# A change to a kernel

A Trainium2 kernel in Tile for eight cores. Each change is traced through the code before it is run; then its result is given, and at the end why.

## The inputs

From the reference program:

~~~python
kernel_name = 'mk_pixart_resid_d1_seqx_r4_2f8f26'
~~~

The reference program's inputs, by name, type and shape, before any split over the cores:

~~~text
x: bfloat16 [2, 1024, 256]
ctx_1024: bfloat16 [2, 154, 256]
condB_tau: bfloat16 [2]
fside_BxS2_0: bfloat16 [2, 154]
L0_xcond_Wq: bfloat16 [256, 256]
L0_xcond_bq: bfloat16 [256]
L0_xcond_Wk: bfloat16 [256, 256]
L0_xcond_bk: bfloat16 [256]
L0_xcond_Wv: bfloat16 [256, 256]
L0_xcond_bv: bfloat16 [256]
L0_xcond_Wo: bfloat16 [256, 256]
L0_xcond_bo: bfloat16 [256]
L0_ffn_router_w: bfloat16 [256, 8]
L0_ffn_router_b: bfloat16 [8]
L0_ffn_w1: bfloat16 [8, 256, 2048]
L0_ffn_b1: bfloat16 [8, 2048]
L0_ffn_w2: bfloat16 [8, 1024, 256]
L0_ffn_b2: bfloat16 [8, 256]
~~~

## The kernel

This version passes the check below.

~~~python
import numpy as np
from concourse import mybir
import concourse.bass as bass
BF = mybir.dt.bfloat16
F32 = mybir.dt.float32
I32 = mybir.dt.int32
U32 = mybir.dt.uint32
F16 = mybir.dt.float16
ALU = mybir.AluOpType
ACTF = mybir.ActivationFunctionType
AX = mybir.AxisListType
S = 154
SP = 160
CAP = 96
NSLOT = 8 * CAP
NWARM = 7
NFILL = 28
def input_shard_spec():
    return {"x": (None, ("core_a", "core_b", "hbm"), None)}
def kernel(tc, ins, outs):
    nc = tc.nc
    out = outs[0]
    x = ins["x"]
    V, A, T, G = nc.vector, nc.scalar, nc.tensor, nc.gpsimd
    with tc.sbuf_pool(name="cst", bufs=1) as cp, tc.sbuf_pool(name="wts", bufs=1) as wp, \
            tc.sbuf_pool(name="wk", bufs=2) as kp, \
            tc.psum_pool(name="ps", bufs=2) as pp:
        def tile_c(shape, dt, name):
            return cp.tile(shape, dt, name=name)
        class Chain:
            def __init__(self):
                self.prev = None
            def __call__(self, *a, **k):
                i = T.matmul(*a, skip_group_check=True, **k)
                if self.prev is not None:
                    tc.add_manual_dep(i.ins, self.prev.ins.name,
                                      mybir.DependencyInfo(mybir.DependencyClass.NoSync,
                                                           mybir.DependencyReason.DATA), reason="bank order")
                self.prev = i
        def after(i, j):
            tc.add_manual_dep(i.ins, j.ins.name,
                              mybir.DependencyInfo(mybir.DependencyClass.NoSync, mybir.DependencyReason.DATA),
                              reason="engine order")
        A.preload_act_table_set("natural_log_exp_and_others")
        ones = tile_c([128, 128], BF, "ones")
        V.memset(ones[:], 1.0)
        ident = tile_c([128, 128], BF, "ident")
        G.memset(ident[:], 1.0)
        G.affine_select(out=ident[:], in_=ident[:], compare_op=ALU.is_equal, fill=0.0, base=0,
                        pattern=[[-1, 128]], channel_multiplier=1)
        warm = pp.tile([128, 512], F32, name="warm", tag="sc3", bufs=1)
        for i in range(NWARM):
            T.matmul(warm[:], ones[:], ones[:].unsqueeze(1).to_broadcast([128, 4, 128]), start=True, stop=True)
        x_sb = tile_c([128, 2, 256], BF, "x_sb")
        ctx_sb = tile_c([128, 2, 256], BF, "ctx_sb")
        ctxr_sb = tile_c([26, 2, 256], BF, "ctxr_sb")
        wnat = {nm: tile_c([128, 2, 256], BF, "n" + nm) for nm in ("Wk", "Wq", "Wv", "Wo")}
        def wload(q, nm):
            q.dma_start(out=wnat[nm][:], in_=ins["L0_xcond_" + nm][:].rearrange("(j p) d -> p j d", p=128))
        taucol = tile_c([128, 2], BF, "taucol")
        drow2 = tile_c([128, 2, S], BF, "drow2")
        V.memset(drow2[:].rearrange("p b s -> p (b s)").bitcast(I32), 0x3F803F80)
        rw_sb = tile_c([128, 2, 8], BF, "rw_sb")
        nc.sync.dma_start(out=x_sb[:], in_=x[:].rearrange("b p d -> p b d"))
        nc.sync.dma_start(out=ctx_sb[:], in_=ins["ctx_1024"][:, 0:128, :].rearrange("b p d -> p b d"))
        wload(nc.sync, "Wk")
        nc.sync.dma_start(out=ctxr_sb[:], in_=ins["ctx_1024"][:, 128:154, :].rearrange("b p d -> p b d"))
        nc.sync.dma_start(out=taucol[:], in_=ins["condB_tau"][:].rearrange("(o b) -> o b", o=1).to_broadcast([128, 2]))
        wload(nc.sync, "Wq")
        wload(nc.sync, "Wv")
        wload(nc.sync, "Wo")
        nc.sync.dma_start(out=rw_sb[:], in_=ins["L0_ffn_router_w"][:].rearrange("(k p) e -> p k e", p=128))
        pidx = np.arange(128)
        cf = np.zeros((128, 32), np.float32)
        cf[:, 0] = 0.25 * (pidx % 32 < 16)
        cf[:, 1] = 0.25 * (pidx % 32 == 16) + 1.0 * (pidx % 32 == 17)
        for h in range(4):
            cf[:, 2 + h] = (pidx // 32 == h)
            cf[:, 6 + h] = (pidx // 32 == h) * (pidx % 32 < 26)
        cf[:, 10:18] = np.arange(8)[None, :]
        cf[:, 18] = 1e-5
        cf[:, 19] = (pidx % 32 == 16)
        cf[:, 20] = (pidx % 32 < 16)
        cst = tile_c([128, 32], F32, "cst")
        hmask = cst[:, 2:6]
        hones = cst[:, 6:10]
        brow = tile_c([128, 4, 256], BF, "brow")
        rbrow = tile_c([1, 8], BF, "rbrow")
        b1n = tile_c([128, 128], BF, "b1n")
        b2_sb = tile_c([8, 256], BF, "b2_sb")
        V.memset(brow[:, 3, :].bitcast(F32), 0.0)
        def rowload(i, nm):
            nc.gpsimd.dma_start(out=brow[0:1, i, :], in_=ins["L0_xcond_" + nm][:].rearrange("(o d) -> o d", o=1))
        nc.gpsimd.dma_start(out=drow2[0:1], in_=ins["fside_BxS2_0"][:].rearrange("(o b) s -> o b s", o=1))
        rowload(0, "bq")
        nc.gpsimd.dma_start(out=cst[:], in_=nc.inline_tensor(cf, name="cst_table")[:])
        rowload(2, "bv")
        rowload(3, "bo")
        nc.gpsimd.dma_start(out=rbrow[:], in_=ins["L0_ffn_router_b"][:].rearrange("(o e) -> o e", o=1))
        nc.gpsimd.dma_start(out=b1n[:], in_=ins["L0_ffn_b1"][:].rearrange("e (m c) -> (e m) c", c=128))
        nc.gpsimd.dma_start(out=b2_sb[:], in_=ins["L0_ffn_b2"][:])
        w1t, w2t = [], []
        for e in range(8):
            t1 = wp.tile([128, 2, 2048], BF, name=f"w1_{e}")
            t2 = wp.tile([128, 8, 256], BF, name=f"w2_{e}")
            w1v = ins["L0_ffn_w1"][e].rearrange("(k p) f -> p k f", p=128)
            w2v = ins["L0_ffn_w2"][e].rearrange("(k p) f -> p k f", p=128)
            n1 = 4 if e < 3 else 2
            fw = 4096 // n1
            for c in range(n1):
                k, f0 = (c * fw) // 2048, (c * fw) % 2048
                nc.sync.dma_start(out=t1[:, k, f0:f0 + fw], in_=w1v[:, k, f0:f0 + fw])
            n2 = 2 if e < 3 else 4 if e == 7 else 1
            for c in range(n2):
                k8 = 8 // n2
                nc.sync.dma_start(out=t2[:, c * k8:(c + 1) * k8], in_=w2v[:, c * k8:(c + 1) * k8])
            w1t.append(t1)
            w2t.append(t2)
        TWk = tile_c([128, 2, 16, 32], BF, "TWk")
        TWq = tile_c([128, 2, 16, 32], BF, "TWq")
        ctxR4 = tile_c([128, 2, 2, 4, 32], BF, "ctxR4")
        Kr = tile_c([128, 2, 4, 4, 32], BF, "Kr")
        qrow = tile_c([128, 16, 32], BF, "qrow")
        krow = tile_c([128, 16, 32], BF, "krow")
        trow = tile_c([128, 2, 128], BF, "trow")
        e0 = tile_c([128, 128], BF, "e0")
        epsc = tile_c([128, 1], F32, "epsc")
        Vp = tile_c([128, 2, 16, 17], BF, "Vp")
        x1 = tile_c([128, 2, 256], F32, "x1")
        def zero(t, *dims):
            V.memset(t[:].rearrange(*dims).bitcast(F32), 0.0)
        V.memset(epsc[:], 1e-5)
        zero(TWk, "p k h e -> p (k h e)")
        zero(TWq, "p k h e -> p (k h e)")
        st1 = tile_c([128, 2, 6], F32, "st1")
        mv1 = tile_c([128, 2, 2], F32, "mv1")
        rs1 = tile_c([128, 2], F32, "rs1")
        for b in range(2):
            V.bn_stats(st1[:, b], x_sb[:, b])
            V.bn_aggr(mv1[:, b], st1[:, b])
        A.activation(rs1[:], mv1[:, :, 1], ACTF.Ln, bias=epsc[:])
        A.activation(rs1[:], rs1[:], ACTF.Exp, scale=-0.5)
        V.scalar_tensor_tensor(rs1[:], rs1[:], 0.25, taucol[:], op0=ALU.mult, op1=ALU.mult)
        zero(krow, "p h e -> p (h e)")
        V.memset(krow[0:2, :, 17:18], -1.0)
        V.memset(krow[0:1, :, 17:18], 0.0)
        V.memset(krow[0:1, :, 16:17], 1.0)
        zero(qrow, "p h e -> p (h e)")
        V.memset(qrow[0:2, :, 16:17], 1.0)
        V.memset(qrow[0:1, :, 16:17], 0.0)
        V.memset(trow[:].rearrange("p b n -> p (b n)").bitcast(I32), 0x3E803E80)
        V.tensor_scalar(trow[0:1], taucol[0:1].unsqueeze(2).to_broadcast([1, 2, 128]), 0.25, None, op0=ALU.mult)
        A.activation(Kr[:].rearrange("p b t h s -> p (b t) (h s)"), ones[:].unsqueeze(1).to_broadcast([128, 8, 128]),
                     ACTF.Copy, scale=0.0)
        A.activation(ctxR4[:].rearrange("p k b h s -> p (k b) (h s)"),
                     ones[:].unsqueeze(1).to_broadcast([128, 4, 128]), ACTF.Copy, scale=0.0)
        zero(e0, "p n -> p n")
        V.memset(e0[0:1], 1.0)
        V.memset(Vp[:, :, :, 16:17], 1.0)
        tri = tile_c([128, 128], BF, "tri")
        G.memset(tri[:], 1.0)
        G.affine_select(out=tri[:], in_=tri[:], compare_op=ALU.is_gt, fill=0.0, base=0,
                        pattern=[[1, 128]], channel_multiplier=-1)
        iota = tile_c([128, 1024], F16, "iota")
        G.iota(iota[:], pattern=[[1, 1024]], base=0, channel_multiplier=0,
               allow_small_or_imprecise_dtypes=True)
        def pe_T(dst_ps, src, k_rows=128):
            T.transpose(dst_ps, src, ident[0:k_rows, 0:k_rows])
        def wtrans(nm):
            ps = pp.tile([128, 2, 256], BF, name="psT", tag="tp")
            for k in range(2):
                for j in range(2):
                    pe_T(ps[:, k, j * 128:(j + 1) * 128], wnat[nm][:, j, k * 128:(k + 1) * 128])
            return ps
        ctxT = tile_c([128, 2, 2, S], BF, "ctxT")
        ps = pp.tile([128, 2, 2, 256], BF, name="psT", tag="tp")
        for b in range(2):
            for k in range(2):
                pe_T(ps[:, k, b, 0:128], ctx_sb[:, b, k * 128:(k + 1) * 128])
        for b in range(2):
            for k in range(2):
                pe_T(ps[:, k, b, 128:154], ctxr_sb[:, b, k * 128:(k + 1) * 128], 26)
        A.copy(ctxT[:].rearrange("p k b s -> p (k b) s"), ps[:, :, :, 0:S].rearrange("p k b s -> p (k b) s"))
        for k in range(2):
            G.tensor_copy(ctxR4[:, k, :, :, 0:26],
                          ctxT[:, k, :, 128:154].unsqueeze(2).to_broadcast([128, 2, 4, 26]))
        ps = wtrans("Wk")
        V.tensor_copy(TWk[:, :, :, 0:16], ps[:].rearrange("p k (h e) -> p k h e", e=16))
        xn = tile_c([128, 2, 256], BF, "xn")
        xnT = tile_c([128, 2, 256], BF, "xnT")
        for b in range(2):
            V.tensor_scalar(xn[:, b], x_sb[:, b], mv1[:, b, 0:1], rs1[:, b:b + 1], op0=ALU.subtract, op1=ALU.mult)
        V.tensor_copy(qrow[0:1, :, 0:16], brow[0:1, 0, :].rearrange("o (h e) -> o h e", e=16))
        ps = wtrans("Wq")
        A.copy(TWq[:, :, :, 0:16], ps[:].rearrange("p k (h e) -> p k h e", e=16))
        ps = pp.tile([128, 2, 256], BF, name="psT", tag="tp")
        for b in range(2):
            for k in range(2):
                pe_T(ps[:, k, b * 128:(b + 1) * 128], xn[:, b, k * 128:(k + 1) * 128])
        V.tensor_copy(xnT[:], ps[:])
        Kp = tile_c([128, 4, 2, S], BF, "Kp")
        Qa = tile_c([128, 4, 256], BF, "Qa")
        for t in range(4):
            ps = pp.tile([128, 2, S], F32, name="psK", tag=f"sc{t}", bufs=1)
            ch = Chain()
            for k in range(2):
                ch(ps[:], TWk[:, k].rearrange("p h e -> p (h e)")[:, t * 128:(t + 1) * 128],
                   ctxT[:, k], start=(k == 0), stop=False)
            ch(ps[:], krow[:].rearrange("p h e -> p (h e)")[:, t * 128:(t + 1) * 128], drow2[:],
               start=False, stop=True)
            A.copy(Kp[:, t], ps[:])
            G.tensor_tensor(Kr[:, :, t, :, 0:26],
                            Kp[:, t, :, 128:154].unsqueeze(2).to_broadcast([128, 2, 4, 26]),
                            hmask.unsqueeze(1).unsqueeze(3).to_broadcast([128, 2, 4, 26]), op=ALU.mult)
        for t in range(4):
            qps = pp.tile([128, 256], F32, name="psQ", tag="mm")
            ch = Chain()
            for k in range(2):
                ch(qps[:], TWq[:, k].rearrange("p h e -> p (h e)")[:, t * 128:(t + 1) * 128],
                   xnT[:, k, :], start=(k == 0), stop=False)
            ch(qps[:], qrow[:].rearrange("p h e -> p (h e)")[:, t * 128:(t + 1) * 128],
               trow[:].rearrange("p b n -> p (b n)"), start=False, stop=True)
            if t % 2 == 0:
                V.tensor_copy(Qa[:, t], qps[:])
            else:
                A.copy(Qa[:, t], qps[:])
        def score_mms(b, Q):
            psr = pp.tile([128, 4, 128], F32, name="psr", tag="mm")
            psm = [pp.tile([128, 4, 128], F32, name="psm", tag=f"sc{h}", bufs=1) for h in range(4)]
            for t in range(4):
                for h in range(4):
                    T.matmul(psm[h][:, t, :], Kp[h * 32:(h + 1) * 32, t, b, 0:128],
                             Q[h * 32:(h + 1) * 32, t, :],
                             start=True, stop=True, tile_position=(h * 32, 0))
            for t in range(4):
                T.matmul(psr[:, t, :], Kr[:, b, t].rearrange("p h s -> p (h s)"), Q[:, t, :],
                         start=True, stop=True)
            pm = kp.tile([128, 4, 4, 128], BF, name="pm")
            pr = kp.tile([128, 4, 128], BF, name="pr")
            for h in range(4):
                A.activation(pm[:, h], psm[h][:], ACTF.Exp)
            A.activation(pr[:], psr[:], ACTF.Exp)
            return pm, pr
        ps_b = [score_mms(0, Qa[:, :, 0:128])]
        Vr = tile_c([128, 2, 4, 4, 17], BF, "Vr")
        WvT = tile_c([128, 2, 256], BF, "WvT")
        WoT = tile_c([128, 2, 272], BF, "WoT")
        ps = wtrans("Wv")
        V.tensor_copy(WvT[:], ps[:])
        G.tensor_copy(Vr[:, :, :, :, 16].rearrange("p b t h -> p (b t) h"),
                      hones.unsqueeze(1).to_broadcast([128, 8, 4]))
        for b in range(2):
            ps = pp.tile([128, 512], F32, name="psV", tag="tp")
            ch = Chain()
            for k in range(2):
                ch(ps[:, 0:256], ctxT[:, k, b, 0:128], WvT[:, k], start=(k == 0), stop=(k == 1))
            for k in range(2):
                ch(ps[:, 256:512], ctxR4[:, k, b].rearrange("p h s -> p (h s)"), WvT[:, k],
                   start=(k == 0), stop=(k == 1))
            V.tensor_copy(Vp[:, b, :, 0:16], ps[:, 0:256].rearrange("p (h e) -> p h e", e=16))
            V.tensor_tensor(Vr[:, b, :, :, 0:16],
                            ps[:, 256:512].rearrange("p (t h e) -> p t h e", h=4, e=16),
                            hones.unsqueeze(1).unsqueeze(3).to_broadcast([128, 4, 4, 16]), op=ALU.mult)
        ps = wtrans("Wo")
        V.tensor_copy(WoT[:, :, 0:256], ps[:])
        ps = pp.tile([128, 2, 8], F32, name="psrw", tag="tp")
        ch = Chain()
        for k in range(2):
            ch(ps[:, 0], ones[:, 0:128], rw_sb[:, k], start=(k == 0), stop=(k == 1))
        ch(ps[:, 1], ones[0:1, 0:128], rbrow[:], start=False, stop=True)
        rwb = tile_c([128, 2, 8], F32, "rwb")
        V.tensor_copy(rwb[:], ps[:])
        rwf = tile_c([128, 2, 8], F32, "rwf")
        rwc = tile_c([128, 2, 2, 8], BF, "rwc")
        for k in range(2):
            V.scalar_tensor_tensor(rwf[:, k], rwb[:, 0], -1.0 / 256, rw_sb[:, k], op0=ALU.mult, op1=ALU.add)
        V.tensor_copy(rwc[:, 0], rwf[:])
        V.tensor_tensor(rwc[:, 1], rwf[:], rwc[:, 0], op=ALU.subtract)
        ps = pp.tile([128, 2, 8], F32, name="pswr", tag="tp")
        ch = Chain()
        for m in range(2):
            for j in range(2):
                for i in range(2):
                    ch(ps[:, m], wnat["Wo"][:, j, m * 128:(m + 1) * 128], rwc[:, i, j],
                       start=(m == 0 and j == 0 and i == 0), stop=(j == 1 and i == 1))
        wrf = tile_c([128, 2, 8], F32, "wrf")
        V.tensor_copy(wrf[:], ps[:])
        V.tensor_copy(WoT[:, :, 256:264], wrf[:])
        V.tensor_tensor(WoT[:, :, 264:272], wrf[:], WoT[:, :, 256:264], op=ALU.subtract)
        ps = pp.tile([128, 4], F32, name="psb", tag="tp")
        ch = Chain()
        for i in range(2):
            for k in range(2):
                ch(ps[:, 2 * i + k:2 * i + k + 1], brow[0:1, 2 + i, k * 128:(k + 1) * 128], ones[0:1, 0:1],
                   start=(i == 0 and k == 0), stop=True)
        bcol = tile_c([128, 4], BF, "bcol")
        V.tensor_copy(bcol[:], ps[:])
        bcb = tile_c([128, 4, 128], BF, "bcb")
        G.tensor_copy(bcb[:], bcol[:].unsqueeze(2).to_broadcast([128, 4, 128]))
        xT = tile_c([128, 2, 256], BF, "xT")
        ps = pp.tile([128, 2, 256], BF, name="psT", tag="tp")
        for b in range(2):
            for k in range(2):
                pe_T(ps[:, k, b * 128:(b + 1) * 128], x_sb[:, b, k * 128:(k + 1) * 128])
        V.tensor_copy(xT[:], ps[:])
        ps = pp.tile([128, 128], BF, name="psT", tag="tp")
        pe_T(ps[:], b1n[:])
        b1T = tile_c([128, 8, 16], F32, "b1T")
        V.tensor_copy(b1T[:].rearrange("p e m -> p (e m)"), ps[:])
        ps_b.append(score_mms(1, Qa[:, :, 128:256]))
        OT = tile_c([128, 2, 256], BF, "OT")
        xn2b = tile_c([128, 2, 256], BF, "xn2b")
        ixf = tile_c([128, 2], F32, "ixf")
        Mh = tile_c([128, 2, 8], BF, "Mh")
        ix8 = tile_c([128, 2, 8], U32, "ix8")
        pos0 = tile_c([128, 2], F32, "pos0")
        iot8 = tile_c([128, 8], U32, "iot8")
        capo = tile_c([1, 2, 8], BF, "capo")
        V.tensor_copy(iot8[:], cst[:, 10:18])
        V.tensor_scalar(capo[:], cst[0:1, 10:18].unsqueeze(1).to_broadcast([1, 2, 8]), float(CAP), None, op0=ALU.mult)
        rs = tile_c([128, 2, 16], F32, "rsum")
        rk = tile_c([128, 2], F32, "rk")
        SelT = tile_c([128, 8, 2, 128], BF, "SelT")
        MhT = tile_c([8, 2, 128], BF, "MhT")
        ysl = tile_c([128, 8, 256], BF, "ysl")
        fin = tile_c([128, 2, 256], BF, "fin")
        def attend(b, pm, pr):
            po = pp.tile([128, 16, 17], F32, name="po", tag="mm")
            ch = Chain()
            for h in range(4):
                for t in range(4):
                    ch(po[:, 4 * t + h, :], pm[:, h, t, :], Vp[:, b, 4 * t + h, :],
                       start=(t == 0 and h == 0), stop=False)
            for t in range(4):
                ch(po[:, 4 * t:4 * t + 4, :].rearrange("p h e -> p (h e)"), pr[:, t, :],
                   Vr[:, b, t].rearrange("p h e -> p (h e)"), start=False, stop=(t == 3))
            V.reciprocal(rs[:, b], po[:, :, 16])
            on = kp.tile([128, 16, 16], BF, name="on")
            V.tensor_tensor(on[:], po[:, :, 0:16], rs[:, b].unsqueeze(2).to_broadcast([128, 16, 16]), op=ALU.mult)
            pt = pp.tile([128, 2, 128], BF, name="pt", tag="tp")
            for k in range(2):
                pe_T(pt[:, k], on[:].rearrange("p h e -> p (h e)")[:, k * 128:(k + 1) * 128])
            V.tensor_copy(OT[:, :, b * 128:(b + 1) * 128], pt[:])
            px = pp.tile([128, 264], F32, name="px", tag=f"sc{b}", bufs=1)
            ch = Chain()
            lgc = px[:, 256:264]
            ch(px[:, 0:256], ident[:], x_sb[:, b], start=True, stop=False)
            ch(px[:, 0:256], e0[:], brow[:, 3, :], start=False, stop=False)
            for k in range(2):
                ch(px[:], bcb[:, k], WoT[:, k, 0:264], start=False, stop=False)
                ch(lgc, bcb[:, k], WoT[:, k, 264:272], start=False, stop=False)
                for i in range(2):
                    ch(lgc, xT[:, k, b * 128:(b + 1) * 128], rwc[:, i, k], start=False, stop=False)
                    ch(lgc, bcb[:, 2 + k], rwc[:, i, k], start=False, stop=False)
            for k in range(2):
                ch(px[:], OT[:, k, b * 128:(b + 1) * 128], WoT[:, k, 0:264], start=False, stop=False)
            for k in range(2):
                ch(lgc, OT[:, k, b * 128:(b + 1) * 128], WoT[:, k, 264:272], start=False, stop=(k == 1))
            st = kp.tile([128, 6], F32, name="st2")
            mv = kp.tile([128, 2], F32, name="mv2")
            rs2 = kp.tile([128, 1], F32, name="rs2")
            nmr = kp.tile([128, 1], F32, name="nmr")
            V.bn_stats(st[:], px[:, 0:256])
            V.bn_aggr(mv[:], st[:])
            A.activation(rs2[:], mv[:, 1:2], ACTF.Ln, bias=epsc[:])
            A.activation(rs2[:], rs2[:], ACTF.Exp, scale=-0.5)
            lg = kp.tile([128, 8], F32, name="lg")
            mx8 = kp.tile([128, 8], F32, name="mx8")
            V.scalar_tensor_tensor(lg[:], lgc, rs2[:], rwb[:, 1], op0=ALU.mult, op1=ALU.add)
            V.max(mx8[:], lg[:])
            V.max_index(ix8[:, b], mx8[:], lg[:])
            V.tensor_tensor(Mh[:, b], iot8[:], ix8[:, b, 0:1].to_broadcast([128, 8]), op=ALU.is_equal)
            V.tensor_scalar(nmr[:], mv[:, 0:1], rs2[:], -1.0, op0=ALU.mult, op1=ALU.mult)
            xa = A.activation(xn2b[:, b], px[:, 0:256], ACTF.Identity, scale=rs2[:], bias=nmr[:])
            return px, xa, ch.prev
        def ranks():
            pk = pp.tile([128, 2, 8], F32, name="pk", tag="mm")
            ch = Chain()
            ch(pk[:].rearrange("p b e -> p (b e)"), ones[0:1, 0:128], capo[:].rearrange("p b e -> p (b e)"),
               start=True, stop=False)
            ch(pk[:, 0], tri[:], Mh[:, 0], start=False, stop=True)
            ch(pk[:, 1], ones[:, 0:128], Mh[:, 0], start=False, stop=False)
            ch(pk[:, 1], tri[:], Mh[:, 1], start=False, stop=True)
            rt = kp.tile([128, 2, 8], F32, name="rt")
            for b in range(2):
                V.scalar_tensor_tensor(rt[:, b], pk[:, b], 0.0, Mh[:, b], op0=ALU.add, op1=ALU.mult,
                                       accum_out=pos0[:, b:b + 1])
        def rank_only():
            G.tensor_copy(ixf[:], ix8[:, :, 0])
            G.tensor_scalar(rk[:], ixf[:], -float(CAP), None, op0=ALU.mult)
            G.tensor_tensor(rk[:], rk[:], pos0[:], op=ALU.add)
        def dispatch(cap, pos):
            ns = 8 * cap
            NH = ns // 2
            Sel = kp.tile([128, 2, ns], BF, name=f"Sel{cap}", bufs=1)
            for c in range(2):
                for b in range(2):
                    last = V.tensor_scalar(Sel[:, b, c * NH:(c + 1) * NH], iota[:, c * NH:(c + 1) * NH],
                                           pos[:, b:b + 1], None, op0=ALU.is_equal)
            Xg = kp.tile([128, 2, ns], BF, name=f"Xg{cap}", bufs=1)
            for c in range(2):
                for m in range(2):
                    pg = pp.tile([128, NH], F32, name="pg", **(dict(tag=f"sc{2 + m}", bufs=1) if c else dict(tag="mm")))
                    for b in range(2):
                        T.matmul(pg[:], xn2b[:, b, m * 128:(m + 1) * 128], Sel[:, b, c * NH:(c + 1) * NH],
                                 start=(b == 0), stop=(b == 1))
                    if m == 0:
                        V.tensor_copy(Xg[:, m, c * NH:(c + 1) * NH], pg[:])
                    else:
                        A.copy(Xg[:, m, c * NH:(c + 1) * NH], pg[:])
            return Sel, Xg, last
        def later_round(cap, r):
            pos = kp.tile([128, 2], F32, name="pos")
            neg = kp.tile([128, 2], F32, name="neg")
            if r:
                V.tensor_scalar(rk[:], rk[:], -float(cap), None, op0=ALU.add)
            V.tensor_scalar(neg[:], rk[:], 0.0, 8192.0, op0=ALU.is_lt, op1=ALU.mult)
            V.tensor_scalar(pos[:], rk[:], float(cap), 8192.0, op0=ALU.is_ge, op1=ALU.mult)
            V.tensor_tensor(pos[:], pos[:], rk[:], op=ALU.add)
            V.tensor_tensor(pos[:], pos[:], neg[:], op=ALU.add)
            V.scalar_tensor_tensor(pos[:], ixf[:], float(cap), pos[:], op0=ALU.mult, op1=ALU.add)
            return pos
        def slot_major(cap, Sel):
            for e2 in range(4):
                pt = pp.tile([128, 4, 128], BF, name="pst2", tag="tp")
                for i in range(2):
                    for b in range(2):
                        e = 2 * e2 + i
                        pe_T(pt[0:cap, 2 * i + b, :], Sel[:, b, e * cap:(e + 1) * cap])
                V.tensor_copy(SelT[0:cap, 2 * e2:2 * e2 + 2].rearrange("p e b n -> p (e b) n"), pt[0:cap])
            pt = pp.tile([8, 2, 128], BF, name="pst3", tag="tp")
            for b in range(2):
                pe_T(pt[:, b], Mh[:, b])
            V.tensor_copy(MhT[:], pt[:])
        def experts(cap, Sel, Xg, b2, last):
            fin_ps = pp.tile([128, 2, 256], F32, name="finps", bufs=1, tag="sc0")
            fch = Chain()
            for e in range(8):
                act = kp.tile([128, 8, cap], BF, name=f"act{cap}")
                for half in range(2):
                    pa = pp.tile([128, 4, cap], F32, name="pa", tag="mm")
                    pgt = pp.tile([128, 4, cap], F32, name="pgt", tag="tp")
                    for i in range(4):
                        m = half * 4 + i
                        for k in range(2):
                            T.matmul(pgt[:, i], w1t[e][:, k, 1024 + m * 128:1024 + (m + 1) * 128],
                                     Xg[:, k, e * cap:(e + 1) * cap], start=(k == 0), stop=(k == 1))
                        for k in range(2):
                            T.matmul(pa[:, i], w1t[e][:, k, m * 128:(m + 1) * 128],
                                     Xg[:, k, e * cap:(e + 1) * cap], start=(k == 0), stop=(k == 1))
                    sg = kp.tile([128, 4, cap], BF, name=f"sg{cap}")
                    for i in range(4):
                        m = half * 4 + i
                        A.activation(sg[:, i], pgt[:, i], ACTF.Sigmoid, bias=b1T[:, e, 8 + m:9 + m])
                    for i in range(4):
                        m = half * 4 + i
                        V.scalar_tensor_tensor(act[:, m], pa[:, i], b1T[:, e, m:m + 1], sg[:, i],
                                               op0=ALU.add, op1=ALU.mult)
                if e == 0:
                    slot_major(cap, Sel)
                py = pp.tile([128, 256], F32, name="py", tag=f"sc{1 + e % 2}", bufs=1)
                for m in range(8):
                    T.matmul(py[0:cap], act[:, m], w2t[e][:, m], start=(m == 0), stop=(m == 7))
                A.copy(ysl[0:cap, e], py[0:cap])
                for b in range(2):
                    fch(fin_ps[:, b], SelT[0:cap, e, b], ysl[0:cap, e], start=(e == 0 and b == 0),
                        stop=(not b2 and e == 7))
            if b2:
                for b in range(2):
                    fch(fin_ps[:, b], MhT[:, b], b2_sb[:], start=False, stop=(b == 1))
            for b in range(2):
                V.tensor_tensor(fin[:, b] if last else x1[:, b], fin_ps[:, b], x1[:, b], op=ALU.add)
        def exact_scores(b):
            Qf = kp.tile([128, 4, 128], BF, name="Qf", bufs=1)
            Mx = kp.tile([128, 16, 32], BF, name="Mxf", bufs=1)
            V.memset(Mx[:], 0.0)
            for t in range(4):
                s1 = [pp.tile([128, S], F32, name="s1", tag=f"sc{h}", bufs=1) for h in range(4)]
                for h in range(4):
                    T.matmul(s1[h][:], Qa[h * 32:(h + 1) * 32, t, b * 128:(b + 1) * 128],
                             Kp[h * 32:(h + 1) * 32, t, b, :],
                             start=True, stop=True, tile_position=(h * 32, 0))
                for h in range(4):
                    V.tensor_reduce(out=Mx[:, 4 * t + h, 17:18], in_=s1[h][:], axis=AX.X, op=ALU.max)
            pmx = pp.tile([128, 4, 128], BF, name="pmx", tag="tp")
            for t in range(4):
                pe_T(pmx[:, t], Mx[:, 4 * t:4 * t + 4, :].rearrange("p h e -> p (h e)"))
            V.tensor_tensor(Qf[:], pmx[:], Qa[:, :, b * 128:(b + 1) * 128], op=ALU.add)
            return score_mms(b, Qf[:])
        pxs, xas, lasts = zip(*[attend(b, *ps_b[b]) for b in range(2)])
        after(A.preload_act_table_set("sigmoid_and_others"), xas[1])
        warm = pp.tile([128, 256], F32, name="warm", tag="tp")
        for i in range(NFILL):
            after(T.matmul(warm[:], ident[:], x_sb[:, 0], start=True, stop=True), lasts[0])
        ranks()
        Sel, Xg, last = dispatch(CAP, pos0)
        for b in range(2):
            after(V.tensor_copy(x1[:, b], pxs[b][:, 0:256]), last)
        rank_only()
        okm = tile_c([128, 32], F32, "okm")
        okm2 = tile_c([128, 32], F32, "okm2")
        bad = tile_c([128, 4], F32, "bad")
        G.tensor_scalar(okm[:], rs[:].rearrange("p b h -> p (b h)"), 1e-20, None, op0=ALU.is_ge)
        G.tensor_scalar(okm2[:], rs[:].rearrange("p b h -> p (b h)"), 1e20, None, op0=ALU.is_le)
        G.tensor_tensor(okm[:], okm[:], okm2[:], op=ALU.mult)
        V.tensor_reduce(out=bad[:, 0:1], in_=okm[:], axis=AX.X, op=ALU.min)
        V.tensor_scalar(bad[:, 1:3], rk[:], float(CAP), None, op0=ALU.is_ge)
        badb = tile_c([128, 2], BF, "badb")
        V.tensor_scalar(badb[:, 0:1], bad[:, 0:1], -1.0, 1.0, op0=ALU.mult, op1=ALU.add)
        V.tensor_tensor(badb[:, 1:2], bad[:, 1:2], bad[:, 2:3], op=ALU.add)
        pfl = pp.tile([1, 2], F32, name="pfl", tag="mm")
        T.matmul(pfl[:], ones[:, 0:1], badb[:], start=True, stop=True)
        fli = tile_c([1, 1], I32, "fli")
        flf = tile_c([1, 1], F32, "flf")
        V.tensor_reduce(out=flf[:], in_=pfl[:], axis=AX.X, op=ALU.add)
        V.tensor_copy(fli[:], flf[:])
        flag = nc.values_load(fli[0:1, 0:1], min_val=0, max_val=1024)
        experts(CAP, Sel, Xg, True, True)
        with tc.If(flag > 0, preferred_fallthrough_block=False):
            for b in range(2):
                px, _, _ = attend(b, *exact_scores(b))
                V.tensor_copy(x1[:, b], px[:, 0:256])
            ranks()
            rank_only()
            for r in range(2):
                pos = later_round(128, r)
                Sel, Xg, _ = dispatch(128, pos)
                experts(128, Sel, Xg, r == 0, r == 1)
        every = tile_c([128, 2, 8, 256], BF, "every")
        with tc.collective(replica_groups=[list(range(8))], shared_outs=[every[:]], sems=2) as cc:
            for b in range(2):
                cc.remote_dma_broadcast_einops(every[:, b], fin[:, b], remote_sem=cc.sems[b],
                                               repeat="R p f -> S p R f")
            for b in range(2):
                cc.wait_inc(cc.sems[b], 16, acquire=[every[:, b]])
        for b in range(2):
            (nc.sync if b == 0 else nc.scalar).dma_start(
                out=out[b].rearrange("(r p) d -> p r d", p=128), in_=every[:, b])
~~~

## The check

Each version is built for the chip and then run in the instruction-level simulator with its race detector on. The run must end, and the outputs must be finite and agree with the reference within bounds. A version can fail by a data race, a semaphore race, a deadlock, NaN or inf, wrong values, a read of memory that it has not written, or a refusal by the build. The simulator fills memory that was never written with NaN and refuses most reads of bytes that still belong to an earlier tile. Tile gives a tile its slot at its first write; tiles of one tag take their slots in the order in which the code first writes them, while other ready work may be reordered; a deadlock over slots is found when the kernel is built.

## Change 1, to the kernel above

~~~diff
--- before.py
+++ after.py
@@ -432,7 +432,9 @@
             for b in range(2):
                 pe_T(pt[:, b], Mh[:, b])
             V.tensor_copy(MhT[:], pt[:])
-        def experts(cap, Sel, Xg, b2, last):
+        def experts(cap, Sel, Xg, b2, last, ext=None):
+            def cols(ap, e):
+                return ap if ext is None else ap.shape_from_register(ext[e])
             fin_ps = pp.tile([128, 2, 256], F32, name="finps", bufs=1, tag="sc0")
             fch = Chain()
             for e in range(8):
@@ -443,11 +445,11 @@
                     for i in range(4):
                         m = half * 4 + i
                         for k in range(2):
-                            T.matmul(pgt[:, i], w1t[e][:, k, 1024 + m * 128:1024 + (m + 1) * 128],
-                                     Xg[:, k, e * cap:(e + 1) * cap], start=(k == 0), stop=(k == 1))
+                            T.matmul(cols(pgt[:, i], e), w1t[e][:, k, 1024 + m * 128:1024 + (m + 1) * 128],
+                                     cols(Xg[:, k, e * cap:(e + 1) * cap], e), start=(k == 0), stop=(k == 1))
                         for k in range(2):
-                            T.matmul(pa[:, i], w1t[e][:, k, m * 128:(m + 1) * 128],
-                                     Xg[:, k, e * cap:(e + 1) * cap], start=(k == 0), stop=(k == 1))
+                            T.matmul(cols(pa[:, i], e), w1t[e][:, k, m * 128:(m + 1) * 128],
+                                     cols(Xg[:, k, e * cap:(e + 1) * cap], e), start=(k == 0), stop=(k == 1))
                     sg = kp.tile([128, 4, cap], BF, name=f"sg{cap}")
                     for i in range(4):
                         m = half * 4 + i
@@ -493,7 +495,19 @@
         for i in range(NFILL):
             after(T.matmul(warm[:], ident[:], x_sb[:, 0], start=True, stop=True), lasts[0])
         ranks()
+        pcn = pp.tile([1, 8], F32, name="pcn", tag="mm")
+        ch = Chain()
+        for b in range(2):
+            ch(pcn[:], ones[:, 0:1], Mh[:, b], start=(b == 0), stop=(b == 1))
+        cnt = tile_c([1, 8], I32, "cnt")
+        V.tensor_scalar(cnt[:], pcn[:], 1.0, float(CAP), op0=ALU.max, op1=ALU.min)
         Sel, Xg, last = dispatch(CAP, pos0)
+        ext = []
+        for e in range(8):
+            n = T.value_load(cnt[0:1, e:e + 1], min_val=1, max_val=CAP)
+            r = T.shape_register(e)
+            T.move_shape([r], [[(1, n)]])
+            ext.append(r)
         for b in range(2):
             after(V.tensor_copy(x1[:, b], pxs[b][:, 0:256]), last)
         rank_only()
@@ -515,7 +529,7 @@
         V.tensor_reduce(out=flf[:], in_=pfl[:], axis=AX.X, op=ALU.add)
         V.tensor_copy(fli[:], flf[:])
         flag = nc.values_load(fli[0:1, 0:1], min_val=0, max_val=1024)
-        experts(CAP, Sel, Xg, True, True)
+        experts(CAP, Sel, Xg, True, True, ext)
         with tc.If(flag > 0, preferred_fallthrough_block=False):
             for b in range(2):
                 px, _, _ = attend(b, *exact_scores(b))
~~~

### Trace

1. Hunks in order.
 - `experts` gains `ext=None` and a helper `cols`, which replaces an access pattern's free shape by a register's shape.
 - The gate matmuls (`pgt`, tag "tp") and value matmuls (`pa`, tag "mm") take `cols(...)` on output and moving operand. The stationary operand `w1t` is unchanged.
 - After `ranks()`: new PSUM tile `pcn` [1,8] F32 on tag "mm", two chained matmuls, and SBUF tile `cnt` [1,8] I32 written by VectorE.
 - After `dispatch`: eight `T.value_load`, `T.shape_register`, `T.move_shape`.
 - The first `experts` call gets `ext`. The two calls inside `tc.If` do not.

2. Is `pcn` legal and correct? `ch(pcn[:], ones[:, 0:1], Mh[:, b], start=(b == 0), stop=(b == 1))`: lhsT is [128,1], rhs [128,8], out [1,8]. The sum over 128 partitions and both b gives the tokens per expert. `Mh[:, b]` is written by the `is_equal` in `attend` for both b before this point. One group in one bank, with the first matmul started, follows the accumulation rule. The count is right.

3. Does `pcn` upset tag "mm" with two slots? Order of first writes: po(0), po(1), pk, pcn, then pg for c=0 m=0 and pg for c=0 m=1. pk takes the slot of po(0), whose readers are the reciprocal and the multiply. pcn takes that of po(1). The first pg takes that of pk, released by the `rt` reads; the second pg takes that of pcn, released by the `cnt` write. The `cnt` write stands before `dispatch`, and needs nothing from it. No cycle arises.

4. Is `cnt` legal? `V.tensor_scalar(cnt[:], pcn[:], 1.0, float(CAP), op0=ALU.max, op1=ALU.min)` has one PSUM input, an int32 SBUF output and immediates. Values lie in 1..96, which matches `min_val=1, max_val=CAP`. An expert with no token still gets one column.

5. Are the registers set before use? `value_load` reads `cnt[0:1, e:e+1]`, a tracked SBUF read on TensorE's own queue. The moves precede `experts` in the text, and the matmuls that use them are on the same engine. `[(1, n)]` is step 1 and count n, matching the unit step of `pgt[:, i]` (96 fp32) and of `Xg[:, k, e*cap:(e+1)*cap]` (bf16). How many shape registers TensorE has, and how the builder orders a register use, are not printed; the Trainium skill does not say. Nothing visible refuses it.

6. Are the moving columns the right ones? The position is `e*96 + rank`, since `capo` gives e*CAP and `tri` adds the rank. So expert e's tokens fill columns 0..n-1 of its 96. Columns n..95 of `Sel` are zero and those of `Xg` are zero. Limiting the matmul to n columns leaves out only empty slots. If n would exceed 96 it is clamped to 96.

7. What do the readers of `pgt` and `pa` cover? The matmuls now write `pgt[:, i, 0:n]`, but `A.activation(sg[:, i], pgt[:, i], ACTF.Sigmoid, ...)` still reads all 96 columns. `V.scalar_tensor_tensor(act[:, m], pa[:, i], b1T[:, e, m:m + 1], sg[:, i], ...)` reads all 96 of `pa` too. Neither goes through `cols`. Who writes columns n..95?

8. Search for a writer. `pgt` is created inside the loop, and its only writers are the k=0 and k=1 matmuls over `cols(pgt[:, i], e)`. No memset precedes them. The `start` flag does not fill either: the Trainium skill's PSUM page says a first matmul clears the status bits of the bank and not its data, and bytes it does not write keep old data. So columns n..95 hold what the slot held before.

9. Numbers for e=0, half=0, i=0. There are 256 tokens over 8 experts, a mean of 32, so with n = 32 as a sample, the bytes written per partition are 0..127 of each 384-byte block. The `pgt` tile is 4*96*4 = 1536 bytes, and bytes 128..383 of block 0 have no write by this tile. The slot's earlier "tp" tenants are `pt` of `attend` (512 bytes), the 1024-byte `warm`, and before those `psT` and others. `pa` follows `pg` tiles of 4*96*4 = 1536 bytes in "mm". The bytes therefore belong to earlier tiles.
   A middle trip, e=4 half=1: the slot held `pst2`, `pst3` or an earlier `pgt`, a different tile each time. The last trip, e=7 half=1, is the same: new tile, n columns written. Only n = 96 for every expert would cover all; since the eight counts sum to 256, that is impossible.

10. Would values be harmed otherwise? The stale columns feed `act`, then `py`, then `ysl` rows n..95. `SelT` is zero in those slots, so a finite stale value multiplies by zero in `fin_ps`. So wrong values are not expected by that path; NaN would need a stale non-finite word. This explains the design, but it does not make the bytes belong to the new tile.

11. Could the check see the write as whole? That depends on whether the register shape or the static shape marks ownership, and the printed lines do not show it. The instruction writes only n columns as executed, and the check refuses a read of bytes still owned by an earlier tile. That favours a refusal at the first Sigmoid.

12. Remaining places. The `tc.If` calls use `ext=None`, so they stay full width with cap 128. `w2t` matmuls read `act[:, m]` in full, which VectorE writes in full. The `e == 0` `slot_major` is untouched.

13. Weighing. The count, registers, slot order and zero slots all close. What does not close is the full-width read of `pgt` and `pa` after an n-column write, certain for some expert on every schedule and met first at e=0's gate if its n is below 96. The forecast is a refused read of another tile's PSUM bytes. The alternative is a pass, if ownership is marked by the static shape.

Verdict before the run: it reads memory that it has not written, or goes out of bounds (chance of passing: 24 in 100).

### Result

The version read memory that it had not written, or went out of bounds.

~~~text
concourse.bass_interp.WorkerFailure: Worker process crashed during simulation: 1 (exit code 1), 2 (exit code 1), 3 (exit code 1), 4 (exit code 1), 5 (exit code 1), 6 (exit code 1), 7 (exit code 1), 8 (exit code 1)
Worker 1 raised RuntimeError: Attempt to read data for psum tensor pgt_812 (id: 49) accessed memory that's potentially conflicting with
- pt_573 (line 340, id: 37)
(The other workers' errors are in this exception's `raised`, and on stderr.)
~~~

## Trying a fix

Steps 7 to 9 found it: `pgt_812` (id 49) is read over all 96 columns, and the unwritten ones may still belong to `pt_573` (line 340, id 37), an earlier "tp" tile. `pa` has the same slip. Both need a full write before the narrowed matmuls.

~~~diff
--- before.py
+++ after.py
@@ -443,4 +443,7 @@
                     pa = pp.tile([128, 4, cap], F32, name="pa", tag="mm")
                     pgt = pp.tile([128, 4, cap], F32, name="pgt", tag="tp")
+                    if ext is not None:
+                        V.memset(pgt[:], 0.0)
+                        V.memset(pa[:], 0.0)
                     for i in range(4):
                         m = half * 4 + i
~~~

Each memset writes all 4*96 fp32 columns, so the slot passes wholly to the new tile; `start=True` clears bits and not data, so columns n..95 stay zero and give finite, unselected rows. No tile is added, and each memset waits only for earlier slot readers. The remaining risk is the shape registers: the matmuls may not be ordered after `move_shape`, or a fault there was hidden by the refused read. Chance of passing: 77 in 100.

The patched version passed the check.

The pass confirms that a full write of `pgt` and `pa` before the narrowed matmuls suffices, with shape registers in use; the patched version was not run on a chip. It cures the fault, and these matmuls give up starting before VectorE's zeroing. "waits only for earlier slot readers" is false: `warm` has none, so the second `pgt` waits for its matmuls. "unselected rows" fails once an expert exceeds 96 tokens; `flag` covers that.

## Why change 1 failed

The check's refusal of bytes still held by an earlier tile decides the case. Before the change, full-width matmuls wrote all that the Sigmoid and the multiply read.

By the code a chip would get right sums: `psV` fills both "tp" banks with finite fp32, `psr` both "mm" banks; later bf16 pairs stay finite. A stale column reaches only its `ysl` row, which zero `SelT` removes unless an expert overflows. Not run.

The trace in hindsight. The verdict before the run was right. Steps 7 and 8 decided it: full-width readers, n-column writers, no fill.

Step 9 lists "the 1024-byte `warm`" as a tenant of the slot at e=0, half=0; `warm` takes the other slot, that of `pt` for b=0. Its "`pa` follows `pg` tiles" leaves out `pfl`, which is written on "mm" in between: the first `pa` follows the second `pg`, the next follows `pfl`. At e=4 half=1, with the two slots taken in turn, the direct predecessor is the `pgt` of e=3 half=1, the last of the three tenants that step 9 allows. Step 6's "leaves out only empty slots" holds only while no expert has more than 96 tokens; beyond that, ranks of 96 and up land in a later expert's columns, or past the last of the 768 columns, and `flag` then sends the kernel to the full-width path in `tc.If`.

The first result settles step 11's doubt: ownership follows the columns actually written. Step 5's doubt about shape registers rested on unprinted builder rules; the build accepted them, and the patched version passed with them. Step 10's doubt about non-finite leftovers closes through `psV` and `psr`; in the patched version those columns are zeroed instead.

To carry over. When a change narrows a matmul's output by a runtime count, check every reader of that PSUM tile: every column that is read must first be written under the tile's own name, by one write or by several, or the readers must be narrowed too. That holds even if the extra columns are later multiplied by zero.
